# A change to a kernel

A Trainium2 kernel in raw Bass. Each change is traced through the code before it is run; then its result is given, and at the end why.

## The inputs

From the reference program:

~~~python
kernel_name = 'mk_adaln_d1_jaxref_r8_c98aa2'
~~~

The reference program's inputs, by name, type and shape:

~~~text
L0_attn_x: float32 [2, 2048, 128]
L0_attn_a_param: float32 [128]
L0_attn_w_in: float32 [8, 16, 16]
L0_attn_w_a: float32 [8, 16, 16]
L0_ffn_rw1: float32 [128, 512]
L0_ffn_rb1: float32 [512]
L0_ffn_rw2: float32 [512, 8]
L0_ffn_rb2: float32 [8]
L0_ffn_w1: float32 [8, 128, 512]
L0_ffn_b1: float32 [8, 512]
L0_ffn_w2: float32 [8, 512, 128]
L0_ffn_b2: float32 [8, 128]
L0_c: float32 [2, 128]
L0_wmod: float32 [128, 768]
~~~

## The kernel

This version passes the check below. Parts that the changes do not touch are left out, as marked.

~~~python
from contextlib import ExitStack
import concourse.bass as bass
from concourse import mybir
ALU = mybir.AluOpType
ACT = mybir.ActivationFunctionType
AX = mybir.AxisListType
F32 = mybir.dt.float32
BF16 = mybir.dt.bfloat16
F16 = mybir.dt.float16
I32 = mybir.dt.int32
U32 = mybir.dt.uint32
P = 128
EPS = 1e-5
GATE_FLOOR = 0.25
def adaln_block(nc, x, a_param, w_in, w_a, rw1, rb1, rw2, rb2, w1, b1, w2, b2, c, wmod, out):
    B, T, D = x.shape
    NH, HB, _ = w_in.shape
    HID = rw1.shape[1]
    NE = rw2.shape[1]
    TOK = B * T
    NT = TOK // P
    GT = 4
    G = GT * P
    NG = TOK // G
    GPB = NG // B
    HC = HID // P
    TOPK = 2
    HALVES = 2
    SL = HALVES * P
# ... lines 30 to 35 stand in the diff
    SMALL = NE - 1
    WHOLE = TOPK * TOK // SL
    FIRST = EARLY + SMALL
    TILES = WHOLE + SMALL
    CLASSES = NG - GPB + 1
    KT = TOK // SL
    NENT = CLASSES * NE
    assert D == P and HC == GT and B == 2 and NG == 8 and EARLY == 9
    x_t = x.rearrange("b (n p) d -> p (b n) d", p=P)
    out_t = out.rearrange("b (n p) d -> p (b n) d", p=P)
    with ExitStack() as ctx:
        def sb(name, shape, dt=F32):
            return ctx.enter_context(nc.sbuf_tensor(name, shape, dt))
        def ps(name, shape, dt=F32):
            return ctx.enter_context(nc.psum_tensor(name, shape, dt))
        def sem(name):
            return ctx.enter_context(nc.semaphore(name))
        sorted_rows = nc.dram_tensor("sorted_rows", [NE * REG + SL, ROW], F32)
        expert_out = nc.dram_tensor("expert_out", [TOPK * TOK, D], F32)
# ... lines 55 to 61 left out
        fold = sb("fold", [P, NE])
        lgq = sb("lgq", [P, G])
# ... lines 64 to 85 left out
        ident = sb("ident", [P, P])
        before = sb("before", [P, P], F16)
# ... lines 88 to 97 left out
        shared = sb("shared", [P, U * SL])
        xn = shared[:, 0:2 * GT * D].rearrange("p (r j d) -> p r j d", r=2, d=D)
        ta = shared[:, 2 * G:4 * G].rearrange("p (r t) -> p r t", r=2)
        wmod_s = shared[:, 4 * G:4 * G + 6 * D]
        csil_b = shared[:, 4 * G + 6 * D:4 * G + 6 * D + B * P].rearrange("p (b t) -> p b t", b=B)
        yo = shared[:, :].rearrange("p (u n d) -> p u n d", u=U, d=D)
        hT = sb("hT", [P, TOK])
        tx = sb("tx", [P, TOK])
# ... lines 106 to 108 left out
        rows = sb("rows", [P, NT, TOPK, ROW])
        h2T = sb("h2T", [P, 2, G])
        hr = [z[:, 0:HC * G].rearrange("p (h t) -> p h t", h=HC) for z in (av, qv)]
        iota_i = sb("iota_i", [P, 512], I32)
# ... lines 113 to 123 left out
        sloti = sb("sloti", [P, TOPK, NT], I32)
        padr = sb("padr", [P, HALVES, ROW])
# ... lines 126 to 139 left out
        begun = sb("begun", [P, CLASSES + 1, NE])
        wide = sb("wide", [P, NE])
        split = sb("split", [P, NE])
        whole_n = sb("whole_n", [P, NE])
        half_n = sb("half_n", [P, NE])
        sofar = sb("sofar", [P, 3, NE])
        over = sb("over", [P, 2])
        nent = sb("nent", [P, NENT])
        upto = sb("upto", [P, NENT])
        base = sb("base", [P, NENT + 1])
        dbase = sb("dbase", [P, NENT])
        hbase = sb("hbase", [P, NE + 1])
        dhbase = sb("dhbase", [P, NE])
        val = sb("val", [P, 2, NENT])
        valh = sb("valh", [P, 2, NE])
        past = sb("past", [P, NENT])
        pasth = sb("pasth", [P, NE])
        picks = sb("picks", [P, 2, NENT])
        pickh = sb("pickh", [P, 2, NE])
# ... lines 159 to 165 stand in the diff
        w1_t = sb("w1_t", [P, 2, WE])
        y01 = [z[:, h * GPB * G + i * TOPK * G:h * GPB * G + (i + 1) * TOPK * G]
               .rearrange("p (k n d) -> p k n d", k=TOPK, d=D)
               for h in range(B) for z in (av, qv) for i in range(GPB // TOPK)]
        bank = [ps(f"bank{i}", [P, 512]) for i in range(8)]
        def sems(*names):
            return [sem(n) for n in names]
        s_x = sems(*(f"s_x{g}" for g in range(NG)))
        s_small, s_smallb, s_turnb, s_colsb, s_csb = sems("s_small", "s_smallb", "s_turnb", "s_colsb", "s_csb")
        s_wmod, s_wc, s_rw, s_w1, s_w2 = sems("s_wmod", "s_wc", "s_rw", "s_w1", "s_w2")
        s_zero, s_ident, s_const, s_wsel, s_wbd, s_turned, s_cols, s_absa, s_ecs, s_esp, s_cs = sems(
            "s_zero", "s_ident", "s_const", "s_wsel", "s_wbd", "s_turned", "s_cols", "s_absa", "s_ecs",
            "s_esp", "s_cs")
        s_modc, s_modb, s_modok, s_softp, s_modrow, s_dve = sems(
            "s_modc", "s_modb", "s_modok", "s_softp", "s_modrow", "s_dve")
        s_var1, s_rstd1, s_xn, s_xnT, s_hT, s_z, s_ta, s_exp, s_u, s_m, s_y, s_yT = sems(
            "s_var1", "s_rstd1", "s_xn", "s_xnT", "s_hT", "s_z", "s_ta", "s_exp", "s_u", "s_m", "s_y", "s_yT")
        s_in = sem("s_in")
        s_silc, s_mods, s_soft, s_early, s_taken = sems("s_silc", "s_mods", "s_soft", "s_early", "s_taken")
        s_bn1, s_mv1, s_bn2, s_mv2, s_b, s_cen, s_best = sems(
            "s_bn1", "s_mv1", "s_bn2", "s_mv2", "s_b", "s_cen", "s_best")
        s_bidf, s_mk, s_both, s_pick, s_slotf, s_late = sems(
            "s_bidf", "s_mk", "s_both", "s_pick", "s_slotf", "s_late")
        s_res, s_var2, s_rstd2, s_h2, s_h2t, s_h2T, s_dup, s_rl1, s_hr, s_lg, s_lgc, s_mask, s_pos, s_lp, s_lgq, s_quart = sems(
            "s_res", "s_var2", "s_rstd2", "s_h2", "s_h2t", "s_h2T", "s_dup", "s_rl1", "s_hr", "s_lg", "s_lgc",
            "s_mask", "s_pos", "s_lp", "s_lgq", "s_quart")
        s_dlt, s_tdl, s_slot, s_cnt, s_tab, s_pads, s_pad, s_found, s_flip = sems(
# ... lines 193 to 206 stand in the diff
        def rank_bank(g):
            return bank[7 if g < GPB else 6][:, GT * NE:2 * GT * NE]
        def counted(n):
            return bank[7 - n][:, 2 * GT * NE:2 * GT * NE + (NENT if n else NE)]
        def gate_bank(g):
            return 2 + 2 * (g % 2) if g < GPB else 4
        def cols(g):
            return slice(g * G, (g + 1) * G)
        def tiles(g):
            return slice(g * GT, (g + 1) * GT)
        PLAN = {
            "tensor": """
                turnc:0 turnb:0 mod:0 turn_x:0 turn_x:1 gates:0 gates:1 modrow:0 turn_x:2 turn_x:3 turn_x:4
                turn_x:5 turn_x:6 gates:2 gates:3 gates:4 turn_y:0 turn_y:1 gates:5 turn_h:0 router:0 router:1
                gates:6 turn_y:2 turn_h:1 router:2 turn_y:3 router:3 router:4 router:5 logits:0 router:6
                router:7 fold:0 logits:1 turn_h:2 turn_h:3 rank:0 router:8 fold:1 router:9 turn_x:7 router:10
                router:11 router:12 rank:1 gates:7 turn_y:4 turn_y:5 logits:2 turn_y:6 router:13 router:14
# ... lines 224 to 233 stand in the diff
                scanin:0 scan:0 consts:0 rowsA:0 input:1 input:2 input:3 scanin:1 scan:1 resid:0 sum2:0 mom2:0 eps2:0 resid:1 sum2:1 mom2:1 eps2:1 cen2:0 norm2:0 scanin:2 scan:2 scanin:3 scan:3
                cen2:1 norm2:1 resid:2 sum2:2 mom2:2 eps2:2 resid:3 sum2:3 mom2:3 eps2:3 cen2:2 norm2:2 cen2:3 norm2:3 best:0 which:0 gap:0 number:0 mask:0 both:0 running:0 shares:0 pick:0 sumup:0 place:0 input:4 input:5 scanin:4 scan:4 norm1:7 scanin:5 scan:5
                best:1 which:1 gap:1 number:1 mask:1 both:1 running:1 input:6 shares:1 pick:1 sumup:1 place:1 scanin:6 scan:6 resid:4 sum2:4 mom2:4 eps2:4 resid:5 sum2:5 mom2:5 eps2:5 input:7 resid:6 sum2:6 mom2:6 eps2:6 best:2 which:2 gap:2 number:2 mask:2 both:2 running:2 scanin:7 scan:7 shares:2 pick:2 sumup:2 place:2 cen2:4 norm2:4
                cen2:5 norm2:5 best:3 which:3 gap:3 number:3 mask:3 both:3 running:3 cen2:6 norm2:6 shares:3 pick:3 sumup:3 place:3 resid:7 sum2:7 mom2:7 eps2:7 best:4 which:4 gap:4 number:4 mask:4 both:4 running:4 shares:4 pick:4 sumup:4 place:4 cen2:7 norm2:7 early0:0 early1:0 early2:0 early3:0 early4:0 early5:0 early6:0 early7:0 best:5 which:5 gap:5 number:5 mask:5 both:5 running:5 shares:5 pick:5 sumup:5 place:5
                w1:0 w1:1 xT:0 xT:1 best:6 which:6 gap:6 number:6 mask:6 both:6 running:6 shares:6 pick:6 sumup:6 place:6 xT:2 w1:2 ad:0 taken0:0 taken1:0 taken2:0 best:7 which:7 gap:7 number:7 mask:7 both:7 running:7 w1:3 xT:3 ad:1
                shares:7 pick:7 sumup:7 place:7 xT:4 w1:4 w1:5 ad:2 xT:5 late0:0 late1:0 late2:0 late3:0 late4:0 late5:0 late6:0 late7:0 late8:0 late9:0 late10:0 late11:0 late12:0 late13:0 late14:0 late15:0 late16:0 late17:0 xT:6 ad:3 xT:7 w1:6 w1:7 ad:4 ad:5
                table3:0 w1:8 xT:8 ad:6 w1:9 w1:10 xT:9 ad:7 w1:11 xT:10 xT:11 ad:8
                xT:12 ad:9 w1:12 w1:13 ad:10 xT:13 xT:14 w1:14 ad:11 xT:15 ad:12 w1:15
                w1:16 ad:13 xT:16 rowsB:0""",
            "scalar": """
                esp:0 ecs:0 modulate:0 modulate:1 tanh:0 tanh:1 decay:0 decay:1 modulate:2 clamp:0 modulate:3
                mult:0 modulate:4 clamp:1 mult:1 tanh:2 tanh:3 decay:2 modulate:5 modulate:6 tanh:4 decay:3
                decay:4 clamp:2 clamp:3 clamp:4 mult:2 mult:3 copy:0 tanh:5 dup:0 decay:5 silu:0 clamp:5
                copy:1 silu:1 silu:2 silu:3 tanh:6 silu:4 silu:5 lgq:0 silu:6 silu:7 dup:1 dup:2 dup:3 lgq:1
                share:0 copy:2 mult:4 mult:5 decay:6 silu:8 silu:9 modulate:7 clamp:6 silu:10 copy:3 share:1
                mult:6 silu:11 tanh:7 silu:12 silu:13 lgq:2 decay:7 clamp:7 mult:7 share:2 silu:14 silu:15
                lgq:3 copy:4 silu:16 silu:17 silu:18 silu:19 share:3 lgq:4 copy:5 copy:6 share:4 silu:20
                silu:21 silu:22 silu:23 silu:24 lgq:5 copy:7 dup:4 silu:25 silu:26 silu:27 silu:28 share:5
                silu:29 silu:30 lgq:6 silu:31 dup:5 dup:6 hid:0 share:6 dup:7 lgq:7 hid:1 share:7 hid:2 sc:0
                sc:1 hid:3 hid:4 hid:5 sc:2 hid:6 sc:3 hid:7 sc:4 sc:5 hid:8 hid:9 sc:6 sc:7 hid:10 sc:8
                hid:11 sc:9 hid:12 hid:13 sc:10 sc:11 sc:12 hid:14 sc:13 hid:15""",
            "gpsimd": """
                ident:0 wsel:0 rstd1:0 rstd1:1 rstd1:2 const:0 rstd1:3 rstd1:4 rstd1:5 rstd1:6 rstd1:7 rstd2:0
                rstd2:1 rstd2:2 rstd2:3 send:0 send:1 send:2 rstd2:4 send:3 rstd2:5 rstd2:6 send:4 send:5
                send:6 rstd2:7 send:7 send:8 send:9 send:10 send:11 send:12 send:13 send:14 send:15 scat:0
                scat:1 scat:2 scat:3 scat:4 scat:5 scat:6 scat:7 scat:8 scat:9 scat:10 scat:11 scat:12""",
        }
        PLAN = {engine: [(part.split(":")[0], int(part.split(":")[1])) for part in parts.split()]
                for engine, parts in PLAN.items()}
        def run(engine, parts):
            for name, n in PLAN[engine]:
# ... lines 265 to 274 stand in the diff
            n = TURNS.index((name, g))
            for k in range(n - 1, -1, -1):
# ... lines 277 to 291 stand in the diff
        def scattered(s):
            return 16 * sum(halves(q) for q in range(s % U, s + 1, U))
        def landed(eng, last):
            for s in range(last - U + 1, last + 1):
                eng.wait_ge(s_sc[s % U], scattered(s))
        @block.sync
        def _(sp):
            sp.dma_start(xs[:, tiles(0), :], x_t[:, tiles(0), :]).then_inc(s_x[0], 16)
            sp.dma_start(wmod_s, wmod).then_inc(s_wmod, 16)
            for g in range(1, GPB):
                sp.dma_start(xs[:, tiles(g), :], x_t[:, tiles(g), :]).then_inc(s_x[g], 16)
            sp.dma_start(rw1_s[:, :], rw1).then_inc(s_rw, 16)
            sp.dma_start(rw2_s[:, :, :], rw2.rearrange("(c p) e -> p c e", p=P)).then_inc(s_rw, 16)
            sp.wait_ge(s_zero, 2)
            sp.dma_start(rb2_c[0:NE, :], rb2.rearrange("(e a) -> e a", a=1)).then_inc(s_rw, 16)
            for g in range(GPB, NG):
                sp.dma_start(xs[:, tiles(g), :], x_t[:, tiles(g), :]).then_inc(s_x[g], 16)
            for e in range(NE):
                sp.dma_start(w1_s[:, e * WE:e * WE + HID], w1[e]).then_inc(s_w1, 16)
                sp.dma_start(w2_s[:, e * W2E:e * W2E + HC * D].rearrange("p (c d) -> p c d", c=HC),
                             w2[e].rearrange("(c p) d -> p c d", p=P)).then_inc(s_w2, 16)
            sp.dma_start(w2_s[:, :].rearrange("p (e w) -> p e w", e=NE)[:, :, HC * D:W2E],
                         b2.unsqueeze(0).to_broadcast([P, NE, D])).then_inc(s_w2, 16)
            def padding(row):
                sp.dma_start(sorted_rows[row, :].rearrange("(n p) r -> p n r", p=P),
                             padr[:, :, :]).then_inc(s_pad, 16)
            sp.wait_ge(s_const, 7)
            padding(slice(NE * REG, NE * REG + SL))
            def load(s, u):
# ... lines 321 to 327 stand in the diff
                    sp.dma_start(y01[g][:, k, :, :],
                                 expert_out[k * TOK + g * G:k * TOK + (g + 1) * G, :]
                                 .rearrange("(n p) d -> p n d", p=P)).then_inc(s_y01[g], 16)
# ... lines 331 to 337 stand in the diff
            for e in range(NE):
                padding(bass.ds(sp.value_load(pad_i[0:1, e:e + 1], min_val=e * REG, max_val=e * REG + TOK), SL))
            sp.wait_ge(s_tab, 2)
            sp.wait_ge(s_pad, 16 * (NE + 1))
            sp.wait_ge(s_disp[1], 16 * TOPK * GPB * GT)
            for s in range(EARLY, TILES):
                load(s, s % U)
            landed(sp, LASTS[GPB - 1])
            for g in range(GPB):
                load_y(g)
            landed(sp, LASTS[GPB])
            load_y(GPB)
            for g in range(GPB):
                sp.wait_ge(s_fin, g + 1)
                sp.dma_start(out_t[:, tiles(g), :], y01[g][:, 0, :, :]).then_inc(s_out, 16)
            for g in range(GPB + 1, NG):
                if LASTS[g] > LASTS[g - 1]:
                    landed(sp, LASTS[g])
                load_y(g)
        @block.gpsimd
        def _(pool):
            p = nc.gpsimd
            def identity(_):
                p.memset(ident[:, :], 0.0).then_inc(s_zero, 1)
# ... lines 362 to 365 left out
                p.affine_select(out=ident[:, :], in_=ident[:, :], compare_op=ALU.not_equal, fill=1.0,
# ... lines 367 to 384 left out
            def constants(_):
# ... lines 386 to 392 left out
                for k, step in enumerate((1, SL, P)):
                    p.iota(iota_i[:, 40 + k:41 + k], pattern=[[0, 1]], base=0, channel_multiplier=step)
                p.iota(iota_i[0:1, 64:64 + EARLY], pattern=[[1, EARLY]], base=0, channel_multiplier=0)
                p.iota(iota_i[0:1, 128:128 + EARLY], pattern=[[SL, EARLY]], base=0, channel_multiplier=0)
                p.iota(iota_i[:, 256:256 + NE * KT], pattern=[[REG, NE], [SL, KT]], base=0,
                       channel_multiplier=0).then_inc(s_const, 1)
                for k in range(TOPK):
                    ins = p.iota(rows_i[:, :, k, D + 1], pattern=[[P, NT]], base=k * TOK, channel_multiplier=1)
                ins.then_inc(s_const, 1)
                p.memset(padr[:, :, :], 0.0).then_inc(s_zero, 1)
                pool.wait_ge(s_zero, 4)
                p.iota(padr_i[:, :, D + 1], pattern=[[P, HALVES]], base=TOPK * TOK,
                       channel_multiplier=1).then_inc(s_const, 1)
            def rstd2(g):
                pool.wait_ge(s_var2, g + 1)
                p.tensor_tensor(rs2[:, tiles(g)], ve2[:, tiles(g)], half_neg[:, :], ALU.pow).then_inc(s_rstd2, 1)
            def dispatch(n):
                pool.wait_ge(s_slot, 2 * n // GT + 1)
                pool.wait_ge(s_dup, 2 * n // GT + 1)
                for t in (2 * n, 2 * n + 1):
                    for k in range(TOPK):
                        p.indirect_dma_start(
                            sorted_rows[:, :], bass.IndirectOffsetOnAxis(ap=sloti[:, k, t:t + 1], axis=0),
                            rows[:, t, k, :], None).then_inc(s_disp[t // (GPB * GT)], 16)
            last_row = pool.to_reg(TOPK * TOK - 1)
            def scatter(s):
# ... lines 419 to 425 stand in the diff
            for s in range(len([part for part in PLAN["gpsimd"] if part[0] == "scat"]), TILES):
                scatter(s)
        @block.scalar
        def _(act):
            act.dma_start(small[0:B, :], c).then_inc(s_small, 16)
            act.dma_start(small[B:B + 1, :], a_param.rearrange("(a p) -> a p", a=1)).then_inc(s_small, 16)
            act.dma_start(wx_c[:, :], w_in.rearrange("h d e -> (h d) e")).then_inc(s_wc, 16)
            act.dma_start(wa_c[:, :], w_a.rearrange("h d e -> (h d) e")).then_inc(s_wc, 16)
            act.dma_start(smallb[0:HC, :], rb1.rearrange("(h p) -> h p", p=P)).then_inc(s_smallb, 16)
            act.dma_start(smallb[HC:NSB, :], b1.rearrange("e (h p) -> (e h) p", p=P)).then_inc(s_smallb, 16)
            def exp_c(_):
                act.wait_ge(s_cols, 1)
                nc.scalar.activation(csil[:, 0, :], cT, ACT.Exp, scale=-1.0).then_inc(s_ecs, 1)
            def exp_a(_):
                act.wait_ge(s_absa, 1)
                nc.scalar.activation(softp[:, 1:2], softp[:, 0:1], ACT.Exp, scale=-1.0).then_inc(s_esp, 1)
            def modulate(g):
                act.wait_ge(s_xnT, g + 1)
                if g == 0:
                    act.wait_ge(s_modok, 1)
                b = g // GPB
                nc.scalar.activation(hT[:, cols(g)], turn_bank("turn_x", g)[:, :], ACT.Identity,
                                     bias=modc[:, 0, b:b + 1], scale=gac[:, 0, b:b + 1]).then_inc(s_hT, 1)
            def gates(g):
# ... lines 450 to 453 left out
                nc.scalar.activation(tx[:, cols(g)], bank[z][:, :], ACT.Tanh, scale=0.5)
                nc.scalar.activation(ta[:, g % 2, :], bank[z + 1][:, :], ACT.Tanh, scale=0.5).then_inc(s_ta, 1)
            def decay(g):
# ... lines 457 to 459 left out
                nc.scalar.activation(av[:, cols(g)], ta[:, g % 2, :], ACT.Exp, bias=softp[:, 6:7],
                                     scale=softp[:, 6:7])
                nc.scalar.activation(qv[:, cols(g)], ta[:, g % 2, :], ACT.Exp, bias=softp[:, 7:8],
                                     scale=softp[:, 7:8]).then_inc(s_exp, 1)
            def one_minus(g):
                act.wait_ge(s_exp, g + 1)
                nc.scalar.activation(qv[:, cols(g)], qv[:, cols(g)], ACT.Relu, bias=gac[:, 2, 0:1],
                                     scale=-0.25).then_inc(s_u, 1)
# ... lines 468 to 478 left out
            def router_silu(n):
                g, h = n // HC, n % HC
                if h == 0 and g == 0:
                    act.wait_ge(s_y, GPB)
# ... lines 483 to 485 left out
                nc.scalar.activation(hr[g % 2][:, h, :], bank[2 + n % 2][:, :], ACT.Silu,
                                     bias=rb1_s[:, h:h + 1]).then_inc(s_hr, 1)
            def gather_logits(g):
# ... lines 489 to 491 left out
                nc.scalar.activation(lgq[:, :], bank[6][:, :], ACT.Identity, bias=rb2_c[:, :]).then_inc(s_lgq, 1)
            def second_share(g):
                act.wait_ge(s_dlt, g + 1)
                nc.scalar.activation(tdl[:, g % 2, :], dlt[:, g % 2, :], ACT.Tanh, scale=0.5).then_inc(s_tdl, 1)
            def hidden(s, u):
                for q in range(2):
                    act.wait_ge(s_l1, 2 * s + q + 1)
                    if q == 0 and s >= 2:
                        act.wait_ge(s_l2, s - 1)
                    for h in (2 * q, 2 * q + 1):
                        ins = nc.scalar.activation(
                            hsT[:, s % 2, h, 0:halves(s) * P],
                            bank[4 + q][:, (h % 2) * SL:(h % 2) * SL + halves(s) * P], ACT.Silu, bias=w1_t[:, s % 2, HID + h:HID + h + 1])
                    ins.then_inc(s_hs, 1)
            def scale_y(s, u):
                act.wait_ge(s_yb, s + 1)
                if s == 0:
                    act.wait_ge(s_m, NG)
                    act.wait_ge(s_y, NG)
                    act.wait_ge(s_xnT, NG)
# ... lines 512 to 518 stand in the diff
                           "share": second_share, "hid": lambda s: hidden(s, s % U),
                           "sc": lambda s: scale_y(s, s % U)})
            def step(s, u):
                scale_y(s - 2, (u - 2) % U)
                if s < TILES:
                    hidden(s, u)
            expert_steps(step, TILES + 2)
            for g in range(GPB, NG):
                act.wait_ge(s_fin, g + 1)
                act.dma_start(out_t[:, tiles(g), :], y01[g][:, 0, :, :]).then_inc(s_out, 16)
            act.wait_ge(s_out, 16 * NG)
        @block.vector
        def _(dve):
            chain = [0]
            def link(ins):
                chain[0] += 1
                ins.then_inc(s_dve, 1)
                dve.wait_ge(s_dve, chain[0])
            v = nc.vector
            def ln1_sums(g):
# ... lines 539 to 572 left out
            def setup(_):
                dve.wait_ge(s_turned, 1)
                v.tensor_copy(smallT[:, :], bank[7][:, 0:NSA]).then_inc(s_cols, 1)
# ... lines 576 to 589 left out
            def columns_b(_):
                dve.wait_ge(s_turnb, 1)
                v.tensor_copy(smallbT[:, :], bank[7][:, 0:NSB]).then_inc(s_colsb, 1)
            def mod_columns0(_):
                dve.wait_ge(s_modc, 1)
                v.tensor_copy(modc[:, :, :],
                              bank[6][:, 0:6 * B].rearrange("p (i b) -> p i b", b=B)).then_inc(s_mods, 1)
# ... lines 597 to 638 left out
            def gated_inputs(g):
                dve.wait_ge(s_ta, g + 1)
                v.scalar_tensor_tensor(tx[:, cols(g)], tx[:, cols(g)], 1.0, hT[:, cols(g)],
                                       ALU.add, ALU.mult).then_inc(s_in, 1)
            def scan_input(g):
                b = g // GPB
# ... lines 645 to 648 left out
                v.scalar_tensor_tensor(tx[:, cols(g)], tx[:, cols(g)], gac[:, 1, b:b + 1], qv[:, cols(g)],
                                       ALU.mult, ALU.mult).then_inc(s_b, 1)
            def scan(g):
                dve.wait_ge(s_b, g + 1)
                if g % GPB:
                    dve.wait_ge(s_y, g)
                init = 0.0 if g % GPB == 0 else yv[:, g * G - 1:g * G]
                v.tensor_tensor_scan(yv[:, cols(g)], av[:, cols(g)], tx[:, cols(g)], init,
# ... lines 657 to 661 left out
            def ln2_centre(g):
                b = g // GPB
# ... lines 664 to 669 left out
            def ln2_scale(g):
                b = g // GPB
# ... lines 672 to 730 left out
            def mod_rows(_):
                dve.wait_ge(s_modb, 1)
                for b in range(B):
                    m = bank[6 + b]
# ... lines 735 to 744 left out
            def constants(_):
# ... lines 746 to 766 left out
                link(v.tensor_tensor(fold[:, :], ident[:, 0:NE], ident[:, P // HC:P // HC + NE], ALU.add))
                for h in range(2, HC):
                    link(v.tensor_tensor(fold[:, :], fold[:, :], ident[:, h * (P // HC):h * (P // HC) + NE], ALU.add))
# ... lines 770 to 772 left out
            def early_0(_):
                dve.wait_ge(s_cnt, 1)
                v.tensor_scalar(level[:, 0, :], counted(0), -float(SL - 1), None, ALU.add).then_inc(s_early, 1)
# ... lines 776 to 782 left out
            def early_3(_):
                dve.wait_ge(s_early, 3)
                v.tensor_scalar(val1[:, 0, :], full[0:1, :], -float(SL), float(REG), ALU.mult, ALU.add)
# ... lines 786 to 812 left out
            def late_0(_):
# ... lines 814 to 819 left out
                v.tensor_scalar(level[:, CLASSES + 1, :], total, -float(SL - 1), None, ALU.add).then_inc(s_late, 1)
# ... lines 821 to 864 left out
            def late_11(_):
# ... lines 866 to 869 left out
                v.scalar_tensor_tensor(base[:, 0:NENT].rearrange("p (c e) -> p c e", e=NE), begun[:, 0:CLASSES, :],
                                       float(SL), ereg[:, :].unsqueeze(1).to_broadcast([P, CLASSES, NE]),
                                       ALU.mult, ALU.add)
                v.scalar_tensor_tensor(hbase[:, 0:NE], whole_n[:, :], float(SL), ereg[:, :], ALU.mult, ALU.add).then_inc(s_late, 1)
# ... lines 874 to 878 left out
            def late_13(_):
                dve.wait_ge(s_late, 13)
                v.scalar_tensor_tensor(val[:, 0, :], nent[:, :], -float(SL), dbase[:, :], ALU.mult, ALU.add)
# ... lines 882 to 890 left out
                dve.wait_ge(s_late, 15)
                v.tensor_reduce(found[:, 0:2], picks[:, :, :], AX.X, ALU.add)
                v.tensor_reduce(found[:, 2:4], pickh[:, :, :], AX.X, ALU.add).then_inc(s_late, 1)
            def late_16(_):
                dve.wait_ge(s_late, 16)
                v.scalar_tensor_tensor(found[:, 0:1], found[:, 0:1], base[:, 0:1], place_n[:, 1:2], ALU.add, ALU.add)
                v.scalar_tensor_tensor(found[:, 2:3], found[:, 2:3], hbase[:, 0:1], place_n[:, 2:3], ALU.add,
                                       ALU.add).then_inc(s_late, 1)
            def late_17(_):
                dve.wait_ge(s_late, 17)
                v.tensor_scalar(found[:, 0:1], found[:, 0:1], float(NE * REG), None, ALU.min)
                v.tensor_scalar(found[:, 2:3], found[:, 2:3], float(NE * REG), None, ALU.min).then_inc(s_found, 1)
            def table_rows(_):
                dve.wait_ge(s_flip, 1)
                turned = bank[6][0:1, :].rearrange("p (k t) -> p k t", t=P)
                v.tensor_copy(tab[:, :, FIRST:TILES], turned[:, 0:2, 0:WHOLE - EARLY])
                v.tensor_copy(tab[:, :, EARLY:FIRST], turned[:, 2:4, 0:SMALL]).then_inc(s_tab, 1)
            def expert_of(s):
                if s == 0 or s == EARLY:
# ... lines 910 to 919 stand in the diff
                if s == 0:
                    dve.wait_ge(s_w1, 16 * NE)
                    dve.wait_ge(s_w2, 16 * (NE + 1))
                if s >= 2:
                    dve.wait_ge(s_hs, 2 * (s - 1))
                held[s] = e
                v.tensor_copy(w1_t[:, s % 2, :], w1_s[:, bass.ds(e * WE, WE)]).then_inc(s_w1t, 1)
            def add_bias(s, u):
                dve.wait_ge(s_l2, s + 1)
# ... lines 929 to 935 stand in the diff
                           "soft0": softplus0, "soft1": softplus1, "soft2": softplus2, "soft3": softplus3,
                           "soft4": softplus4, "soft5": softplus5, "soft6": softplus6, "soft7": softplus7,
                           "mods0": mod_columns0, "mods1": mod_columns1, "mods2": mod_columns2, "mods3": mod_columns3,
                           "csilb": spread_c, "colsb": columns_b, "rowsA": mod_rows, "rowsB": gate_rows,
                           "consts": constants, "norm1": ln1_norm, "input": gated_inputs, "scanin": scan_input,
                           "scan": scan, "resid": residual, "sum2": ln2_sums, "mom2": ln2_moments, "eps2": ln2_eps,
                           "cen2": ln2_centre, "norm2": ln2_scale, "best": best_logits, "which": best_experts,
                           "gap": logit_gap, "number": expert_numbers, "mask": masks, "both": both_masks,
                           "running": running_masks, "shares": shares, "pick": pick_places, "sumup": sum_places,
                           "place": whole_places, "early0": early_0, "early1": early_1, "early2": early_2,
                           "early3": early_3, "early4": early_4, "early5": early_5, "early6": early_6, "early7": early_7,
                           "taken0": entries_0, "taken1": entries_1, "taken2": entries_2,
                           "late0": late_0, "late1": late_1, "late2": late_2, "late3": late_3, "late4": late_4,
                           "late5": late_5, "late6": late_6, "late7": late_7, "late8": late_8, "late9": late_9,
                           "late10": late_10, "late11": late_11, "late12": late_12, "late13": late_13, "late14": late_14,
                           "late15": late_15, "late16": late_16, "late17": late_17,
                           "table3": table_rows,
                           "xT": lambda s: take_x(s, s % U), "w1": lambda s: weights1(s, s % U),
                           "ad": lambda s: add_bias(s, s % U)})
            def combine(g):
                b = g // GPB
# ... lines 957 to 960 left out
                v.tensor_tensor(f0, f0, xs[:, tiles(g), :], ALU.add).then_inc(s_fin, 1)
            def step(s, u):
                add_bias(s - 2, (u - 2) % U)
                if s + 1 < TILES:
                    take_x(s + 1, (u + 1) % U)
                    weights1(s + 1, (u + 1) % U)
                if 0 <= s - LASTS[0] - 6 <= GPB:
                    combine(s - LASTS[0] - 6)
            expert_steps(step, TILES + 2)
            for g in range(GPB + 1, NG):
                combine(g)
        @block.tensor
        def _(pe):
            t = nc.tensor
            def transpose_group(dst, src):
                for j in range(GT):
                    ins = t.transpose(dst[:, j * P:(j + 1) * P], src(j), ident[:, :])
                return ins
            def small_turn(_):
                pe.wait_ge(s_ident, 1)
                pe.wait_ge(s_small, 32)
                t.transpose(bank[7][:, 0:NSA], small[:, :], ident[0:NSA, 0:NSA]).then_inc(s_turned, 1)
            def biases_turn(_):
                pe.wait_ge(s_cols, 1)
                pe.wait_ge(s_smallb, 32)
                t.transpose(bank[7][:, 0:NSB], smallb[:, :], ident[0:NSB, 0:NSB]).then_inc(s_turnb, 1)
            def modulation(_):
                pe.wait_ge(s_cs, 1)
                pe.wait_ge(s_wmod, 16)
                for i in range(6):
                    ins = t.matmul(bank[6][:, i * B:(i + 1) * B], wmod_s[:, i * D:(i + 1) * D], csil[:, 0, :],
                                   start=True, stop=True)
                ins.then_inc(s_modc, 1)
            def modulation_rows(_):
# ... lines 995 to 997 left out
                for b in range(B):
                    ins = t.matmul(bank[6 + b][:, 0:3 * D], csil_b[:, b, :], wmod_s[:, 3 * D:6 * D],
# ... lines 1000 to 1005 left out
            def gate_products(g):
# ... lines 1007 to 1009 left out
                if g >= 2:
                    pe.wait_ge(s_ta, g - 1 if g < GPB else g)
                z = gate_bank(g)
                t.matmul(bank[z][:, :], wx_bd[:, :], hT[:, cols(g)], start=True, stop=True)
                t.matmul(bank[z + 1][:, :], wa_bd[:, :], hT[:, cols(g)], start=True, stop=True).then_inc(s_z, 1)
            def y_transpose(g):
                pe.wait_ge(s_y, g + 1)
                wait_turn_bank(pe, "turn_y", g)
                transpose_group(turn_bank("turn_y", g),
                                lambda j: yv[:, g * G + j * P:g * G + (j + 1) * P]).then_inc(s_yT, 1)
# ... lines 1020 to 1023 left out
            def router(n):
                g, h = n // HC, n % HC
                if n == 0:
                    pe.wait_ge(s_rw, 48)
                    pe.wait_ge(s_ta, GPB - 1)
# ... lines 1029 to 1032 left out
                t.matmul(bank[2 + n % 2][:, :], rw1_s[:, h * P:(h + 1) * P], h2T[:, g % 2, :],
                         start=True, stop=True).then_inc(s_rl1, 1)
            def logits(g):
# ... lines 1036 to 1039 left out
                else:
                    pe.wait_ge(s_lgq, g)
                    if g > GPB:
                        pe.wait_ge(s_slot, g)
                for h in range(HC):
                    part = slice(h * (P // HC), (h + 1) * (P // HC))
                    ins = t.matmul(bank[6][part, :], rw2_q[:, h, :], hr[g % 2][:, h, :], start=True, stop=True)
                ins.then_inc(s_lp, 1)
            def fold_logits(g):
# ... lines 1049 to 1051 left out
                for j in range(GT):
                    ins = t.matmul(logit_bank(g)[:, j * NE:(j + 1) * NE], lgq[:, j * P:(j + 1) * P], fold[:, :],
                                   start=True, stop=True)
                ins.then_inc(s_lg, 1)
            def ranks(g):
                pe.wait_ge(s_mask, g + 1)
                if g >= 1:
                    pe.wait_ge(s_slot, g)
                t.matmul(rank_bank(g), before[:, :], mboth[:, g, 1:, :].rearrange("p j e -> p (j e)"),
                         start=True, stop=False)
                for i in range(GT):
                    ins = t.matmul(rank_bank(g)[:, i * NE:GT * NE].rearrange("p (j e) -> p j e", e=NE), ones_h[:, :],
                                   mboth[:, g, i, :].unsqueeze(1).to_broadcast([P, GT - i, NE]),
                                   start=False, stop=(i == GT - 1))
                ins.then_inc(s_pos, 1)
            def count(n):
                pe.wait_ge(s_slot, (n + 1) * GPB)
                to = counted(n) if n == 0 else counted(n).rearrange("p (c e) -> p c e", e=NE)
                rhs = mboth[:, GPB, 0, :] if n == 0 else mboth[:, GPB:NG + 1, 0, :]
                t.matmul(to, ones_h[:, :], rhs, start=True, stop=True).then_inc(s_cnt, 1)
            def flip_table(_):
                pe.wait_ge(s_found, 1)
# ... lines 1074 to 1088 stand in the diff
                pe.wait_ge(s_w1t, s + 1)
                pe.wait_ge(s_xT, s + 1)
                for h in range(HC):
                    if h % 2 == 0 and s >= 1:
                        pe.wait_ge(s_hs, 2 * (s - 1) + h // 2 + 1)
                    ins = t.matmul(bank[4 + h // 2][:, (h % 2) * SL:(h % 2) * SL + halves(s) * P],
                                   w1_t[:, s % 2, h * P:(h + 1) * P], xT[:, s % 2, 0:halves(s) * P],
                                   start=True, stop=True)
                    if h % 2:
                        ins.then_inc(s_l1, 1)
            def layer2(s, u):
                if s == 0:
                    pe.wait_ge(s_w2, 16 * (NE + 1))
                if s == 0 or s == EARLY:
                    pe.wait_ge(s_tab, 1 if s < EARLY else 2)
# ... lines 1104 to 1123 stand in the diff
            expert_steps(step, TILES + 1)
_INS = ['L0_attn_x', 'L0_attn_a_param', 'L0_attn_w_in', 'L0_attn_w_a', 'L0_ffn_rw1', 'L0_ffn_rb1', 'L0_ffn_rw2',
        'L0_ffn_rb2', 'L0_ffn_w1', 'L0_ffn_b1', 'L0_ffn_w2', 'L0_ffn_b2', 'L0_c', 'L0_wmod']
_OUTS = [((2, 2048, 128), 'float32')]
def kernel(**inputs):
    import numpy as _np
    import concourse.bacc as _bacc
    from concourse import mybir as _mybir
    from concourse.bass_utils import run_bass_kernel_spmd as _run
    nc = _bacc.Bacc("TRN2", target_bir_lowering=False, num_devices=1)
    arrays, args = {}, []
    for name in _INS:
        a = _np.ascontiguousarray(inputs[name])
        arrays[f"in_{name}_dram"] = a
        args.append(nc.dram_tensor(f"in_{name}_dram", a.shape, _mybir.dt.from_np(a.dtype), kind="ExternalInput").ap())
    for i, (shape, dtype) in enumerate(_OUTS):
        dt = _mybir.dt.from_np(_np.dtype(dtype))
        args.append(nc.dram_tensor(f"out_{i}_dram", shape, dt, kind="ExternalOutput").ap())
    adaln_block(nc, *args)
# ... lines 1143 to 1145 left out
~~~

## The check

Each version is built for the chip and then run in the instruction-level simulator with its race detector on. The run must end, and the outputs must be finite and agree with the reference within bounds. A version can fail by a data race, a semaphore race, a deadlock, NaN or inf, wrong values, a read of memory that it has not written, or a refusal by the build. The simulator fills memory that was never written with NaN and refuses most reads of bytes that still belong to an earlier tile.

## Change 1, to the kernel above

~~~diff
--- before.py
+++ after.py
@@ -30,6 +30,8 @@
     REG = TOK + SL
     ROW = D + 2
     WE = HID + HC
+    SQ = 32
+    LOADS = P // SQ + 1
     W2E = HC * D + D
     U = 12
     EARLY = (GPB * G * TOPK - NE * (SL - 1)) // SL + 1
@@ -159,7 +161,8 @@
         found = sb("found", [P, 4])
         tab = sb("tab", [1, 2, TILES], I32)
         pad_i = sb("pad_i", [1, NE], I32)
-        xr = tx[:, 0:U * HALVES * ROW].rearrange("p (u n r) -> p u n r", u=U, n=HALVES)
+        xq = tx[:, 0:U * SL].rearrange("p (u t) -> p u t", u=U)
+        xr = sb("xr", [P, U, HALVES, ROW - D])
         hsT = hT[:, 0:2 * HC * SL].rearrange("p (r h t) -> p r h t", r=2, h=HC)
         yb = sb("yb", [P, 2, HALVES, D])
         xT = sb("xT", [P, 2, SL])
@@ -193,14 +196,14 @@
             "s_dlt", "s_tdl", "s_slot", "s_cnt", "s_tab", "s_pads", "s_pad", "s_found", "s_flip")
         s_disp = sems("s_disp0", "s_disp1")
         s_xr = sems(*(f"s_xr{i}" for i in range(U)))
-        s_txp, s_xT, s_w1t, s_l1, s_hs, s_l2, s_yb, s_yo, s_fin = sems(
-            "s_txp", "s_xT", "s_w1t", "s_l1", "s_hs", "s_l2", "s_yb", "s_yo", "s_fin")
+        s_xT, s_w1t, s_l1, s_hs, s_l2, s_yb, s_yo, s_fin = sems(
+            "s_xT", "s_w1t", "s_l1", "s_hs", "s_l2", "s_yb", "s_yo", "s_fin")
         s_out = sem("s_out")
         s_sc = sems(*(f"s_sc{i}" for i in range(U)))
         s_y01 = sems(*(f"s_y01_{g}" for g in range(NG)))
         rows_i = rows[:, :, :, :].bitcast(I32)
         padr_i = padr[:, :, :].bitcast(I32)
-        xr_i = xr.bitcast(I32)
+        xr_i = xr[:, :, :, :].bitcast(I32)
         block = ctx.enter_context(nc.Block())
         def logit_bank(g):
             return bank[7 if g < GPB else 6][:, 0:GT * NE]
@@ -224,10 +227,10 @@
                 router:15 fold:2 rank:2 logits:3 turn_h:4 turn_y:7 fold:3 router:16 router:17 router:18
                 router:19 rank:3 logits:4 turn_h:5 fold:4 turn_h:6 count:0 router:20 router:21 rank:4
                 router:22 router:23 router:24 logits:5 turn_h:7 router:25 fold:5 router:26 router:27 router:28
-                router:29 rank:5 router:30 logits:6 tx:0 router:31 tx:1 fold:6 tx:2 l1:0 rank:6 l1:1 logits:7
-                l2:0 fold:7 l1:2 tx:3 l2:1 rank:7 tx:4 l1:3 l2:2 count:1 tx:5 tx:6 l2:3 l1:4 l1:5 flip:0 tx:7
-                l2:4 l1:6 tx:8 l2:5 l1:7 l2:6 l1:8 l2:7 tx:9 tx:10 l1:9 l2:8 tx:11 l1:10 tx:12 l2:9 tx:13
-                l1:11 l2:10 l1:12 tx:14 l2:11 l1:13 tx:15 l2:12 l1:14 tx:16 l2:13 l1:15 l2:14""",
+                router:29 rank:5 router:30 logits:6 router:31 fold:6 l1:0 rank:6 l1:1 logits:7
+                l2:0 fold:7 l1:2 l2:1 rank:7 l1:3 l2:2 count:1 l2:3 l1:4 l1:5 flip:0
+                l2:4 l1:6 l2:5 l1:7 l2:6 l1:8 l2:7 l1:9 l2:8 l1:10 l2:9
+                l1:11 l2:10 l1:12 l2:11 l1:13 l2:12 l1:14 l2:13 l1:15 l2:14""",
             "vector": """
                 setup:0 sum1:0 mom1:0 eps1:0 sum1:1 mom1:1 eps1:1 silc0:0 silc1:0 silc2:0 soft0:0 soft1:0 soft2:0 soft3:0 soft4:0 soft5:0 soft5:1 soft5:2 soft5:3 soft5:4 soft5:5 soft5:6 soft6:0 soft7:0 colsb:0 norm1:0 norm1:1 csilb:0 mods0:0 mods1:0 mods2:0 mods3:0 sum1:2 mom1:2 eps1:2
                 sum1:3 mom1:3 eps1:3 sum1:4 mom1:4 eps1:4 sum1:5 mom1:5 eps1:5 sum1:6 mom1:6 eps1:6 input:0 norm1:2 norm1:3 norm1:4 norm1:5 norm1:6 sum1:7 mom1:7 eps1:7
@@ -265,10 +268,8 @@
                 parts[name](n)
         READ = {"turn_x": s_hT, "turn_y": s_res, "turn_h": s_h2T}
         TURNS = [part for part in PLAN["tensor"] if part[0] in READ]
-        DUAL = len([part for part in PLAN["tensor"][:PLAN["tensor"].index(("tx", 0))] if part[0] in READ])
         def turn_slot(name, g):
-            n = TURNS.index((name, g))
-            return n % 2 if n < DUAL else 0
+            return TURNS.index((name, g)) % 2
         def turn_bank(name, g):
             return bank[turn_slot(name, g)]
         def wait_turn_bank(pe, name, g):
@@ -277,15 +278,12 @@
                 if turn_slot(*TURNS[k]) == turn_slot(name, g):
                     pe.wait_ge(READ[TURNS[k][0]], TURNS[k][1] + 1)
                     break
-        def wait_tile_bank(pe, name, s):
-            for k in range(DUAL - 1, -1, -1):
-                if turn_slot(*TURNS[k]) == 1:
-                    pe.wait_ge(READ[TURNS[k][0]], TURNS[k][1] + 1)
-                    break
         LASTS = [min(FIRST + ((g + 1) * G * TOPK + NE * (SL - 1)) // SL - EARLY, TILES) - 1 for g in range(NG)]
         LASTS[0:GPB] = [LASTS[GPB - 1]] * GPB
         def halves(s):
             return 1 if EARLY <= s < FIRST else HALVES
+        def out_bank(s):
+            return 1 if s >= FIRST and s % 2 else 7
         def expert_steps(body, last):
             for s in range(FIRST, last):
                 body(s, s % U)
@@ -321,7 +319,11 @@
                 r = sp.value_load(tab[0:1, 0, s:s + 1], min_val=0, max_val=NE * REG)
                 if s >= U:
                     sp.wait_ge(s_sc[u], scattered(s - U))
-                sp.dma_start(xr[:, u, 0:halves(s), :], sorted_rows[bass.ds(r, halves(s) * P), :]
+                for q in range(P // SQ):
+                    sp.dma_start(xq[q * SQ:(q + 1) * SQ, u, 0:halves(s) * P].rearrange("r (i c) -> r i c", c=SQ),
+                                 sorted_rows[bass.ds(r, halves(s) * P), q * SQ:(q + 1) * SQ]
+                                 .rearrange("(i r) c -> r i c", r=SQ)).then_inc(s_xr[u], 16)
+                sp.dma_start(xr[:, u, 0:halves(s), :], sorted_rows[bass.ds(r, halves(s) * P), D:ROW]
                              .rearrange("(n p) r -> p n r", p=P)).then_inc(s_xr[u], 16)
             def load_y(g):
                 for k in range(TOPK):
@@ -331,7 +333,7 @@
             sp.wait_ge(s_tab, 1)
             sp.wait_ge(s_disp[0], 16 * TOPK * GPB * GT)
             for s in range(EARLY):
-                if s * HALVES * ROW + HALVES * ROW > GPB * G and s * HALVES * ROW <= GPB * G:
+                if s * SL + SL > GPB * G and s * SL <= GPB * G:
                     sp.wait_ge(s_y, NG)
                 load(s, s % U)
             sp.wait_ge(s_pads, 1)
@@ -419,7 +421,7 @@
                 pool.wait_ge(s_yo, s + 1)
                 for n in range(halves(s)):
                     p.indirect_dma_start(
-                        expert_out[:, :], bass.IndirectOffsetOnAxis(ap=xr_i[:, s % U, n, D + 1:D + 2], axis=0),
+                        expert_out[:, :], bass.IndirectOffsetOnAxis(ap=xr_i[:, s % U, n, 1:2], axis=0),
                         yo[:, s % U, n, :], None, bounds_check=last_row, oob_is_err=False).then_inc(s_sc[s % U], 16)
             run("gpsimd", {"ident": identity, "wsel": blocks, "rstd1": rstd1, "const": constants,
                            "rstd2": rstd2, "send": dispatch, "scat": scatter})
@@ -512,7 +514,7 @@
                     act.wait_ge(s_modb, 1)
                 for n in range(halves(s)):
                     ins = nc.scalar.activation(yo[:, u, n, :], yb[:, s % 2, n, :], ACT.Copy,
-                                               scale=xr[:, u, n, D:D + 1])
+                                               scale=xr[:, u, n, 0:1])
                 ins.then_inc(s_yo, 1)
             run("scalar", {"ecs": exp_c, "esp": exp_a, "modulate": modulate, "tanh": gates, "decay": decay,
                            "clamp": one_minus, "mult": multiplier, "copy": router_copy, "dup": duplicate, "silu": router_silu, "lgq": gather_logits,
@@ -910,10 +912,10 @@
                     dve.wait_ge(s_tab, 1 if s < EARLY else 2)
                 return dve.value_load(tab[0:1, 1, s:s + 1], min_val=0, max_val=NE - 1)
             def take_x(s, u):
-                dve.wait_ge(s_txp, s + 1)
+                dve.wait_ge(s_xr[u], 16 * LOADS * (s // U + 1))
                 if s >= 2:
                     dve.wait_ge(s_l1, 2 * (s - 1))
-                v.tensor_copy(xT[:, s % 2, 0:halves(s) * P], bank[1][:, 0:halves(s) * P]).then_inc(s_xT, 1)
+                v.transpose(xT[:, s % 2, 0:halves(s) * P], xq[:, u, 0:halves(s) * P]).then_inc(s_xT, 1)
             held = {}
             def weights1(s, u):
                 e = expert_of(s)
@@ -929,7 +931,7 @@
                 if s >= 2:
                     dve.wait_ge(s_yo, s - 1)
                 v.tensor_tensor(yb[:, s % 2, 0:halves(s), :],
-                                bank[7][:, 0:halves(s) * D].rearrange("p (n d) -> p n d", d=D),
+                                bank[out_bank(s)][:, 0:halves(s) * D].rearrange("p (n d) -> p n d", d=D),
                                 w2_s[:, bass.ds(held[s] * W2E + HC * D, D)].unsqueeze(1).to_broadcast([P, halves(s), D]),
                                 ALU.add).then_inc(s_yb, 1)
             run("vector", {"sum1": ln1_sums, "mom1": ln1_moments, "eps1": ln1_eps, "setup": setup, "silc0": silu_c0, "silc1": silu_c1, "silc2": silu_c2,
@@ -1074,15 +1076,6 @@
                 for k in range(4):
                     ins = t.transpose(bank[6][0:1, k * P:(k + 1) * P], found[:, k:k + 1], ident[:, :])
                 ins.then_inc(s_flip, 1)
-            def turn_rows(s, u):
-                pe.wait_ge(s_xr[u], 16 * (s // U + 1))
-                if s == 0:
-                    wait_tile_bank(pe, "tx", s)
-                else:
-                    pe.wait_ge(s_xT, s)
-                for n in range(halves(s)):
-                    ins = t.transpose(bank[1][:, n * P:(n + 1) * P], xr[:, u, n, 0:D], ident[:, :])
-                ins.then_inc(s_txp, 1)
             def layer1(s, u):
                 if s == 0:
                     pe.wait_ge(s_ta, NG)
@@ -1104,20 +1097,18 @@
                 e = pe.value_load(tab[0:1, 1, s:s + 1], min_val=0, max_val=NE - 1)
                 pe.wait_ge(s_hs, 2 * (s + 1))
                 if s >= 1:
-                    pe.wait_ge(s_yb, s)
+                    pe.wait_ge(s_yb, s - 1 if s > FIRST else s)
                 for n in range(halves(s)):
                     for h in range(HC):
-                        ins = t.matmul(bank[7][:, n * D:(n + 1) * D], hsT[:, s % 2, h, n * P:(n + 1) * P],
+                        ins = t.matmul(bank[out_bank(s)][:, n * D:(n + 1) * D], hsT[:, s % 2, h, n * P:(n + 1) * P],
                                        w2_s[:, bass.ds(e * W2E + h * D, D)], start=(h == 0), stop=(h == HC - 1))
                 ins.then_inc(s_l2, 1)
             run("tensor", {"turnc": small_turn, "turnb": biases_turn, "mod": modulation, "modrow": modulation_rows,
                            "turn_x": xn_transpose, "gates": gate_products, "turn_y": y_transpose,
                            "turn_h": h2_transpose, "router": router, "logits": logits, "fold": fold_logits, "rank": ranks, "count": count, "flip": flip_table,
-                           "tx": lambda s: turn_rows(s, s % U), "l1": lambda s: layer1(s, s % U),
+                           "l1": lambda s: layer1(s, s % U),
                            "l2": lambda s: layer2(s, s % U)})
             def step(s, u):
-                if s + 1 < TILES:
-                    turn_rows(s + 1, (u + 1) % U)
                 if s < TILES:
                     layer1(s, u)
                 layer2(s - 1, (u - 1) % U)
~~~

### Trace

1. The hunks, in order.
 - `SQ = 32`, `LOADS = P // SQ + 1` = 5.
 - `xq` becomes a view of `tx` with U slots of SL columns. `xr` becomes its own tensor [P, 12, 2, 2].
 - `s_txp` is removed, and `xr_i` is a bitcast of the new tensor.
 - The PE plan loses every `tx:` part.
 - `DUAL` and `wait_tile_bank` are removed. `turn_slot` always alternates, and `out_bank(s)` is added.
 - `load` issues four block DMAs and one narrow DMA on `s_xr[u]`.
 - The `s_y` guard in the early loads is restated for a pitch of SL.
 - Scatter reads index column 1 and scale_y reads column 0.
 - `take_x` waits on `s_xr` and runs `v.transpose` from `xq`.
 - `add_bias` and `layer2` use `out_bank(s)`, and layer2's `s_yb` wait is relaxed by one above FIRST.
 - `turn_rows` is removed.

2. Constants. EARLY = 9 with GPB*G*TOPK = 4096 and SL = 256 fits NE = 8: (4096 - 2040)//256 + 1 = 9. Then SMALL = 7, FIRST = 16, WHOLE = 32, TILES = 39. Tiles 9..15 have one half and the others have two.

3. Do the new slots overwrite live `tx`? `xq` takes 12 * 256 = 3072 columns of 4096. Slots 0..7 cover 0..2047, the columns of groups 0..3. Before the first load, sp waits for `s_disp[0]`, all 64 dispatches of those groups, and these depend on their scans. The guard at s = 7 gives 2048 > 2048, false. At s = 8 it gives 2304 > 2048 and 2048 <= 2048, true, so `s_y >= NG` comes before slot 8 touches column 2048. The boundary holds.

4. Semaphore totals. Each load of slot u adds 5 * 16 = 80. Tile 0 waits for 80 on `s_xr[0]`, tile 12 for 160, tile 38 (slot 2, 38//12 = 3) for 320. The full total is needed each time, so a partial completion of one DMA cannot stand in for another. Reload of slot 0 at s = 12 waits for `s_sc[0] >= scattered(0)` = 32. That scatter follows `s_yo`, add_bias, layer2, layer1 and take_x of tile 0. The old contents of both `xq` and `xr` have been consumed by then.

5. `xr` is read by scale_y and scatter without their own wait on `s_xr`. Scale_y waits on `s_yb >= s + 1`, which descends through `s_l2`, `s_hs`, `s_l1` and `s_xT` from take_x, whose count includes the narrow DMA. ROW - D = 2, so old columns D and D + 1 become 0 and 1. Gate and index match.

6. Removed PE parts. Layer1 still waits on `s_xT >= s + 1` and `s_w1t >= s + 1`. The vector plan has xT:0 after w1:1, and xT:0 now waits only for DMA. At s >= 2, take_x waits for `s_l1 >= 2 * (s - 1)`, both halves of tile s - 2, which frees the `xT` slot. No remaining wait names `s_txp`. No cycle appears.

7. Turn banks. All 24 turn parts stood before `tx:0` in the old list; the last was turn_h:7 and `tx:0` followed logits:6. So DUAL was 24 and `n % 2` gives the same banks as before.

8. Bank 1 as an output bank. Tile 16 uses bank 7, tile 17 bank 1, tile 18 bank 7. Tile 16 waits for `s_yb >= 16`: tile 15 has been read out of bank 7. Tile 17 waits for 16 also, and writes bank 1 while DVE may read bank 7. Tile 18 waits for 17, so tile 16 has been read. Tile 38 waits for 37, so tile 36 has been read. Earlier users of bank 1 are the turns, and their readers finished before the routing that the late tiles depend on. No collision is seen. Accumulation groups in each bank run one after another, so a `start` clears no open group.

9. What must the DVE transpose receive? The Trainium skill page "VectorE: DVE Perf Modes" says this path transposes independent 32x32 blocks, not the whole 128x128. So out[32q + a, 32i + b] = in[32q + b, 32i + a]. For `xT[d, token]`, the input must be xq[32q + r, 32i + c] = X[32i + r, 32q + c], where X is the tile's rows.

10. Does the DMA give this? The destination is `.rearrange("r (i c) -> r i c", c=SQ)`, shape [32, 8, 32] for two halves. The source is `.rearrange("(i r) c -> i r c", r=SQ)`, shape [8, 32, 32]. The first two dims are in opposite order. The neighbouring narrow load puts its partition dim first on both sides, `"(n p) r -> p n r"`; this one does not.

11. Following the elements in access order: destination (r, i) has run number 8r + i. The source's run number k is row k, since i and r in order i, r walk the rows plainly. So xq[32q + r, 32i + c] = X[8r + i, 32q + c]. By example, destination partition 0, block 1 gets row 1 where row 32 is needed, and partition 1, block 0 gets row 8 where row 1 is needed. With one half the shapes are [32, 4, 32] and [4, 32, 32], and the row is 4r + i.

12. Does a later step undo this? After the transpose, xT column 32i + b holds row 8b + i. Layer1 and layer2 keep column order, so output partition p of half n is column 128n + p. Scale_y multiplies it by `xr[:, u, n, 0:1]`, and scatter sends it to `xr_i[:, s % U, n, 1:2]`; both are loaded as row 128n + p. Column 1 carries row 8 yet gets row 1's gate and destination. Nothing printed permutes it back. Every tile is affected, so results go to the wrong tokens, finite but wrong.

13. Might the build refuse first? Element counts agree: 8192 on each side, in 32-element runs of 128 bytes, and three dims on each side. The source's two outer dims form one even walk of rows, which can be split as 32 by 8. Whether the builder compares shapes or only sizes is not printed, and the Trainium skill does not say. Its account of the DMA engine count takes the slowest dims of the two patterns separately, which suits differing splits. A refusal remains the main alternative.

14. Other checks. The transpose reads and writes SBUF, with both dims multiples of 32, start partition 0 on both sides. The DMA destinations start at partitions 0, 32, 64 and 96 and the blocks stay in their rows. The new `xr` costs 192 bytes per partition, small growth. All source rows stay within `r` to r + 255, as before.

15. Weighing: semaphores, slots and banks close. The order `i r c` against `r i c` is met on every schedule at tile 0. If accepted by size, it permutes tokens against their gates and destinations, giving finite wrong outputs; if shapes are compared, the build would stop. The forecast is wrong values, with a refusal second.

Verdict before the run: it gives wrong values (chance of passing: 4 in 100).

### Result

The version passed the check.

## Why change 1 passed

A near version failed with a data race:

~~~text
PsumBankConflict: PSUM bank conflict (core 0): PE WRITE(bank7) and the earlier DVE READ(bank7) both use PSUM bank 7, partitions 0-31, and nothing orders them: the earlier instruction is DVE instruction #594 and engine PE is only synchronized with DVE instructions through #593.
Prior Instruction I-4054 : DVE TensorTensor out=[dt.float32@yb_set+256:[[512, 128], [1, 128]]] in=[dt.float32@bank7_set:[[512, 128], [1, 128]], dt.float32@w2_s_set:R[DVE_tmp_4061][[5120, 128], [1, 128]]] op=AluOpType.add  update:S[s_yb]++1
[cut]
~~~

From that version to this one:

~~~diff
--- before.py
+++ after.py
@@ -1098,5 +1098,5 @@
                 pe.wait_ge(s_hs, 2 * (s + 1))
                 if s >= 1:
-                    pe.wait_ge(s_yb, s - 1 if s >= FIRST else s)
+                    pe.wait_ge(s_yb, s - 1 if s > FIRST else s)
                 for n in range(halves(s)):
                     for h in range(HC):
~~~

The tightest place is tile 16, the last one that must keep the full wait; tile 17 is the first one allowed a looser wait. `out_bank(s)` returns bank 1 only for odd tiles with `s >= FIRST`, and FIRST is 16, so tiles 15 and 16 both use bank 7. `pe.wait_ge(s_yb, s - 1 if s > FIRST else s)` makes tile 16 wait for 16, so `add_bias` of tile 15 has finished reading. From tile 17 the banks alternate, and waiting for s - 1 covers tile s - 2, the previous user of the same bank (for tile 17, bank 1's earlier users are the turns).

The near version had `s >= FIRST`, so tile 16 waited for only 15. Its message names PE's write to bank 7 against DVE #594, with PE synchronized only through #593. That DVE add writes `yb_set+256`, the odd slot, with 128 columns, one half: this fits tile 15, though the message prints no tile number. The Trainium skill's PSUM page says engines must be kept apart per bank and quadrant, so the ordering matters on the chip too, but a chip run was not made.

The pass also shows that the new loads and the block transpose gave values within the bounds. How `dma_start` pairs the two differently ordered patterns is not printed.

The trace in hindsight. The conclusion drawn from steps 9, 11 and 12 went wrong. Step 11 paired `"r (i c) -> r i c"` with `"(i r) c -> i r c"` by flat run number and got row 8r + i. Given the block transpose of step 9 and the unpermuted columns of step 12, correct tokens need row 32i + r. The pass speaks against the row permutation, but no message shows which premise failed. Step 13 admitted that the builder's treatment of differing shapes was unprinted, yet step 15 took flat pairing for granted in any build that accepted the shapes, and left 4 in 100 for a pass. The printed code offered a warning: `r=SQ` on the source and `c=SQ` on the destination give exactly the needed mapping when axes are matched by name. That shows intent; it does not prove the pairing rule.

Step 3 also miscounted: `16 * TOPK * GPB * GT` is 32 dispatches of 16, not 64. Step 8 read the tile 16 boundary correctly. It closed bank 1's earlier users without quoting their waits.

To carry over. When an output starts alternating between two PSUM banks partway through a loop, check the first tiles after the switch by hand: the relaxed wait is valid only once the previous tile used the other bank. A forecast of wrong values should not rest on an unprinted rule for pairing DMA shapes.
